# First trip of the engine loops peeled off in the query, key/value, output-projection and feed-forward phases

A Trainium2 kernel in raw Bass, reviewed for correctness before it was run.

## The reference

~~~python
import numpy as np
import jax
import jax.numpy as jnp
def _softmax(x, axis=-1):
    return jax.nn.softmax(x, axis=axis)
def _gelu(x):
    return jax.nn.gelu(x, approximate=True)
def _silu(x):
    return jax.nn.silu(x)
def _sigmoid(x):
    return jax.nn.sigmoid(x)
def _layernorm(x, axis=-1, eps=1e-05):
    m = jnp.mean(x, axis=axis, keepdims=True)
    v = jnp.var(x, axis=axis, keepdims=True)
    return (x - m) / jnp.sqrt(v + eps)
def _scatter_add(tgt, idx, src, axis=0):
    return tgt.at[idx].add(src)
def _segment_sum(src, seg, n):
    return jax.ops.segment_sum(src, seg, n)
kernel_name = 'mk_xattn_ffn_d1_seqx_r4_bdc1bd'
def setup_inputs(seed: int=0):
    np.random.seed(seed)
    _w = jnp.asarray
    def _rec_inputs():
        import jax
        import jax.numpy as jnp
        _rk = jax.random.key(seed)
        x = 7.22e-05 + 1 * jax.random.normal(jax.random.fold_in(_rk, 1), (4, 512, 512), jnp.float32)
        _lenS = 512 - jax.random.randint(jax.random.fold_in(_rk, 7), (4,), 0, max(1, 512 // 4) + 1, jnp.int32)
        _lenS2 = 1601 - jax.random.randint(jax.random.fold_in(_rk, 8), (4,), 0, max(1, 1601 // 4) + 1, jnp.int32)
        _ctx_2048P = jax.random.normal(jax.random.fold_in(_rk, 11), (4, 16, 512), jnp.float32)
        _ctx_2048c = jax.random.dirichlet(jax.random.fold_in(_rk, 511), 0.3 * jnp.ones((16,), jnp.float32), (4, 1601))
        _ctx_2048t = jnp.einsum('bsk,bkd->bsd', _ctx_2048c, _ctx_2048P)
        _ctx_2048t = _ctx_2048t * jax.lax.rsqrt(jnp.mean(jnp.square(_ctx_2048t)) + 1e-12) * 0.953939
        ctx_2048 = -0.000514642 + 1.00011 * (_ctx_2048t + 0.3 * jax.random.normal(jax.random.fold_in(_rk, 611), (4, 1601, 512), jnp.float32))
        return (x, ctx_2048)
    x, ctx_2048 = _rec_inputs()
    def _L0_xattn_setup():
        import jax, jax.numpy as jnp
        import numpy as np
        D_MODEL = 512
        NUM_HEADS = 16
        HEAD_DIM = D_MODEL // NUM_HEADS
        def _fq_sym(x, axis):
            s = jnp.max(jnp.abs(x), axis=axis, keepdims=True) / 127.0
            s = jnp.maximum(s, 1e-08)
            q = jnp.clip(jnp.round(x / s), -127.0, 127.0) * s
            return x + jax.lax.stop_gradient(q - x)
        def _fq_unsigned(x, axis):
            s = jnp.max(x, axis=axis, keepdims=True) / 255.0
            s = jnp.maximum(s, 1e-08)
            q = jnp.clip(jnp.round(x / s), 0.0, 255.0) * s
            return x + jax.lax.stop_gradient(q - x)
        key = jax.random.key(seed)
        ks = jax.random.split(key, 8)
        B, N, M, C = (2, 512, 128, D_MODEL)
        return {'x': jax.random.normal(ks[0], (B, N, C), jnp.float32), 'cond': jax.random.normal(ks[1], (B, M, C), jnp.float32), 'Wq': jax.random.normal(ks[2], (C, C), jnp.float32) * 0.02, 'bq': jnp.zeros((C,), jnp.float32), 'Wkv': jax.random.normal(ks[3], (C, 2 * C), jnp.float32) * 0.02, 'bkv': jnp.zeros((2 * C,), jnp.float32), 'Wp': jax.random.normal(ks[4], (C, C), jnp.float32) * 0.02, 'bp': jnp.zeros((C,), jnp.float32)}
    _L0_xattn_all = _L0_xattn_setup()
    _L0_xattn_in = {k: v for k, v in _L0_xattn_all.items() if k in ('Wq', 'bq', 'Wkv', 'bkv', 'Wp', 'bp')}
    del _L0_xattn_all
    def _L0_ffn_setup():
        import jax, jax.numpy as jnp
        import numpy as np
        BLOCK = 32
        BITS = 8
        def bf16_round(x):
            return x.astype(jnp.bfloat16).astype(jnp.float32)
        def mx_quant(x):
            s = x.shape
            xb = x.reshape(s[:-1] + (s[-1] // BLOCK, BLOCK))
            amax = jnp.max(jnp.abs(xb), axis=-1, keepdims=True)
            shared_exp = jnp.floor(jnp.log2(jnp.where(amax > 0, amax, 1.0)))
            scale = jnp.exp2(shared_exp - (BITS - 2))
            q = jnp.clip(jnp.round(xb / scale), -2.0 ** (BITS - 1), 2.0 ** (BITS - 1) - 1) * scale
            q = jnp.where(amax > 0, q, 0.0).reshape(s)
            return x + jax.lax.stop_gradient(q - x)
        def mx_linear(x, W, b):
            y = jnp.einsum('btk,ok->bto', mx_quant(x), mx_quant(W))
            return bf16_round(y + b)
        def mx_layernorm(x, w, b, eps=1e-05):
            mu = jnp.mean(x, axis=-1, keepdims=True)
            var = jnp.mean(jnp.square(x - mu), axis=-1, keepdims=True)
            return bf16_round((x - mu) * jax.lax.rsqrt(var + eps) * w + b)
        def mx_gelu(x):
            c = jnp.float32(0.7978845608028654)
            return bf16_round(0.5 * x * (1.0 + jnp.tanh(c * (x + 0.044715 * x * x * x))))
        key = jax.random.key(seed)
        ks = jax.random.split(key, 5)
        B, S, H = (2, 512, 512)
        inputs = jax.random.normal(ks[0], (B, S, H), dtype=jnp.float32)
        ln_w = jnp.ones((H,), dtype=jnp.float32)
        ln_b = jnp.zeros((H,), dtype=jnp.float32)
        W1 = jax.random.normal(ks[1], (4 * H, H), dtype=jnp.float32) * (1.0 / np.sqrt(H))
        b1 = jnp.zeros((4 * H,), dtype=jnp.float32)
        W2 = jax.random.normal(ks[2], (H, 4 * H), dtype=jnp.float32) * (1.0 / np.sqrt(4 * H))
        b2 = jnp.zeros((H,), dtype=jnp.float32)
        return {'inputs': inputs, 'ln_w': ln_w, 'ln_b': ln_b, 'W1': W1, 'b1': b1, 'W2': W2, 'b2': b2}
    _L0_ffn_all = _L0_ffn_setup()
    _L0_ffn_in = {k: v for k, v in _L0_ffn_all.items() if k in ('ln_w', 'ln_b', 'W1', 'b1', 'W2', 'b2')}
    del _L0_ffn_all
    return {'x': x, 'ctx_2048': ctx_2048, 'L0_xattn_Wq': _L0_xattn_in['Wq'], 'L0_xattn_bq': _L0_xattn_in['bq'], 'L0_xattn_Wkv': _L0_xattn_in['Wkv'], 'L0_xattn_bkv': _L0_xattn_in['bkv'], 'L0_xattn_Wp': _L0_xattn_in['Wp'], 'L0_xattn_bp': _L0_xattn_in['bp'], 'L0_ffn_ln_w': _L0_ffn_in['ln_w'], 'L0_ffn_ln_b': _L0_ffn_in['ln_b'], 'L0_ffn_W1': _L0_ffn_in['W1'], 'L0_ffn_b1': _L0_ffn_in['b1'], 'L0_ffn_W2': _L0_ffn_in['W2'], 'L0_ffn_b2': _L0_ffn_in['b2']}
def reference(x, ctx_2048, L0_xattn_Wq, L0_xattn_bq, L0_xattn_Wkv, L0_xattn_bkv, L0_xattn_Wp, L0_xattn_bp, L0_ffn_ln_w, L0_ffn_ln_b, L0_ffn_W1, L0_ffn_b1, L0_ffn_W2, L0_ffn_b2):
    import jax
    import jax.numpy as jnp
    def _L0_xattn_ref(x, cond, Wq, bq, Wkv, bkv, Wp, bp):
        import jax, jax.numpy as jnp
        import numpy as np
        D_MODEL = 512
        NUM_HEADS = 16
        HEAD_DIM = D_MODEL // NUM_HEADS
        def _fq_sym(x, axis):
            s = jnp.max(jnp.abs(x), axis=axis, keepdims=True) / 127.0
            s = jnp.maximum(s, 1e-08)
            q = jnp.clip(jnp.round(x / s), -127.0, 127.0) * s
            return x + jax.lax.stop_gradient(q - x)
        def _fq_unsigned(x, axis):
            s = jnp.max(x, axis=axis, keepdims=True) / 255.0
            s = jnp.maximum(s, 1e-08)
            q = jnp.clip(jnp.round(x / s), 0.0, 255.0) * s
            return x + jax.lax.stop_gradient(q - x)
        B, N, C = x.shape
        H, hd = (NUM_HEADS, HEAD_DIM)
        q = (x @ Wq + bq).reshape(1, B * N, H, hd)
        kv = (cond @ Wkv + bkv).reshape(1, -1, 2, H, hd)
        k, v = (kv[:, :, 0], kv[:, :, 1])
        scale = 1.0 / np.sqrt(hd).astype(np.float32)
        q = jnp.transpose(q * scale, (0, 2, 1, 3))
        k = jnp.transpose(k, (0, 2, 1, 3))
        v = jnp.transpose(v, (0, 2, 1, 3))
        q = _fq_sym(q, axis=-1)
        k = _fq_sym(k, axis=-1)
        v = _fq_sym(v, axis=2)
        attn = jnp.einsum('bhqd,bhkd->bhqk', q, k)
        attn = jax.nn.softmax(attn.astype(jnp.float32), axis=-1)
        attn = _fq_unsigned(attn, axis=-1)
        out = jnp.einsum('bhqk,bhkd->bhqd', attn, v)
        out = jnp.transpose(out, (0, 2, 1, 3)).reshape(B, N, C)
        return out @ Wp + bp
    def _L0_ffn_ref(inputs, ln_w, ln_b, W1, b1, W2, b2):
        import jax, jax.numpy as jnp
        import numpy as np
        BLOCK = 32
        BITS = 8
        def bf16_round(x):
            return x.astype(jnp.bfloat16).astype(jnp.float32)
        def mx_quant(x):
            s = x.shape
            xb = x.reshape(s[:-1] + (s[-1] // BLOCK, BLOCK))
            amax = jnp.max(jnp.abs(xb), axis=-1, keepdims=True)
            shared_exp = jnp.floor(jnp.log2(jnp.where(amax > 0, amax, 1.0)))
            scale = jnp.exp2(shared_exp - (BITS - 2))
            q = jnp.clip(jnp.round(xb / scale), -2.0 ** (BITS - 1), 2.0 ** (BITS - 1) - 1) * scale
            q = jnp.where(amax > 0, q, 0.0).reshape(s)
            return x + jax.lax.stop_gradient(q - x)
        def mx_linear(x, W, b):
            y = jnp.einsum('btk,ok->bto', mx_quant(x), mx_quant(W))
            return bf16_round(y + b)
        def mx_layernorm(x, w, b, eps=1e-05):
            mu = jnp.mean(x, axis=-1, keepdims=True)
            var = jnp.mean(jnp.square(x - mu), axis=-1, keepdims=True)
            return bf16_round((x - mu) * jax.lax.rsqrt(var + eps) * w + b)
        def mx_gelu(x):
            c = jnp.float32(0.7978845608028654)
            return bf16_round(0.5 * x * (1.0 + jnp.tanh(c * (x + 0.044715 * x * x * x))))
        x = bf16_round(inputs)
        residual = bf16_round(inputs)
        h = mx_layernorm(x, ln_w, ln_b)
        h = mx_linear(h, W1, b1)
        h = mx_gelu(h)
        h = mx_linear(h, W2, b2)
        return bf16_round(residual + h)
    x = x + _L0_xattn_ref(_layernorm(x, axis=-1), ctx_2048, L0_xattn_Wq, L0_xattn_bq, L0_xattn_Wkv, L0_xattn_bkv, L0_xattn_Wp, L0_xattn_bp)
    x = x + _L0_ffn_ref(_layernorm(x, axis=-1), L0_ffn_ln_w, L0_ffn_ln_b, L0_ffn_W1, L0_ffn_b1, L0_ffn_W2, L0_ffn_b2)
    return x
_drawn_inputs = setup_inputs
def setup_inputs(seed=0):
    import zlib
    import numpy as np
    out = dict(_drawn_inputs(seed))
    spreads = {'L0_xattn_bq': (0.0, 2.0),
     'L0_xattn_bkv': (0.0, 0.1),
     'L0_xattn_bp': (0.0, 0.1),
     'L0_ffn_ln_w': (1.0, 0.2),
     'L0_ffn_ln_b': (0.0, 0.1),
     'L0_ffn_b1': (0.0, 0.1),
     'L0_ffn_b2': (0.0, 0.1)}
    factors = {'L0_xattn_Wq': 7.623}
    for name, (base, spread) in spreads.items():
        noise = np.random.default_rng([zlib.crc32(name.encode()), seed]).standard_normal(out[name].shape)
        drawn = base * np.exp(spread * noise) if base else spread * noise
        out[name] = jnp.asarray(drawn.astype(out[name].dtype))
    for name, factor in factors.items():
        out[name] = (out[name] * factor).astype(out[name].dtype)
    return out
~~~

## The kernel before

This version passed the check below.

Parts that the change does not touch are left out, as marked.

~~~python
import math
from contextlib import ExitStack
import concourse.bass as bass
from concourse import mybir
F32 = mybir.dt.float32
BF16 = mybir.dt.bfloat16
FP16 = mybir.dt.float16
I32 = mybir.dt.int32
ALU = mybir.AluOpType
ACT = mybir.ActivationFunctionType
AX = mybir.AxisListType
ds = bass.ds
P = 128
BANK = 512
ROUND = 1.5 * 2.0 ** 23
EPS = 1e-5
TINY_SCALE = 1e-8
MX = 32
MX_FLOOR = 2.0 ** -119
class Steps:
    def __init__(self, eng, sem, base=0):
        self.eng, self.sem, self.value = eng, sem, base
# ... lines 23 to 28 left out
class Phase:
# ... lines 30 to 36 left out
    def sb(self, name, shape, dt=F32):
        return self.stack.enter_context(self.nc.sbuf_tensor(f"{self.name}_{name}", shape, dt))
    def ps(self, name, shape, dt=F32):
        return self.stack.enter_context(self.nc.psum_tensor(f"{self.name}_{name}", shape, dt))
    def sem(self, name):
        return self.stack.enter_context(self.nc.semaphore(f"{self.name}_{name}"))
# ... lines 43 to 56 left out
def make_identities(nc, ident, ident16, identf):
    with Phase(nc, "ident") as ph:
# ... lines 59 to 61 left out
        def _(pool):
# ... lines 63 to 65 left out
            for m in (ident, ident16, identf):
                nc.gpsimd.affine_select(out=m[:], in_=m[:], compare_op=ALU.not_equal, fill=1.0, base=0,
                                        pattern=[[-1, P]], channel_multiplier=1).then_inc(done, 1)
            pool.wait_ge(done, 3)
def project_queries(nc, A, identf, ident, qscale, neg_qscale, q_dram):
    T, C, H, HD = A.T, A.C, A.H, A.HD
    NT, CC = T // P, C // P
    LOADS = 4
    with Phase(nc, "q") as ph:
# ... lines 75 to 91 left out
        var_ready, root_ready = ph.sem("var_ready"), ph.sem("root_ready")
        steps_sem = ph.sem("vector_steps")
        xn_ready, xT_ready, xT_copied = ph.sem("xn_ready"), ph.sem("xT_ready"), ph.sem("xT_copied")
        q_ready, q_taken = ph.sem("q_ready"), ph.sem("q_taken")
# ... lines 96 to 114 left out
        def _(dve):
            dve.wait_ge(x_loaded, 16 * LOADS)
            with dve.Fori(0, NT) as t:
                nc.vector.bn_stats(stats[:, t, :], x[:, t, :]).then_inc(steps_sem, 1)
            dve.wait_ge(steps_sem, NT)
            steps = Steps(dve, steps_sem, NT)
            join_moments(nc, steps, stats[:], mean[:], var_eps[:], rec[:], C)
            nc.vector.tensor_scalar(var_eps[:], var_eps[:], EPS, None, ALU.add).then_inc(var_ready, 1)
# ... lines 123 to 128 left out
            steps.then_wait(nc.vector.reciprocal(rstd[:], rec[:]))
            base = steps.value
            def normalise(t):
                nc.vector.tensor_scalar(xn[:, t % 2, :], x[:, t, :], mean[:, ds(t, 1)], rstd[:, ds(t, 1)],
                                        ALU.subtract, ALU.mult).then_inc(xn_ready, 1)
            def quantise(t):
                steps = Steps(dve, steps_sem, t * 6 + base)
                dve.wait_ge(qi_ready, t)
                dve.wait_ge(q_ready, t + 1)
                nc.vector.tensor_tensor(qf[:], ps_q[:, t % 2, :], bq[:], ALU.add).then_inc(q_taken, 1)
                dve.wait_ge(q_taken, t + 1)
                steps.then_wait(nc.vector.tensor_reduce(amax[:], qh, AX.X, ALU.max, apply_absolute_value=True))
                steps.then_wait(nc.vector.tensor_scalar(amax[:], amax[:], HD ** -0.5, 1.0 / 127.0,
                                                        ALU.mult, ALU.mult))
                nc.vector.tensor_scalar(neg_qscale[:, t, :], amax[:], TINY_SCALE, -1.0, ALU.max, ALU.mult)
                nc.vector.tensor_scalar(qscale[:, t, :], amax[:], TINY_SCALE, None, ALU.max)
                steps.then_wait(nc.vector.tensor_scalar(inv[:], amax[:], TINY_SCALE, None, ALU.max))
                steps.then_wait(nc.vector.reciprocal(inv[:], inv[:]))
                steps.then_wait(nc.vector.tensor_scalar(inv[:], inv[:], HD ** -0.5, None, ALU.mult))
                steps.then_wait(nc.vector.tensor_tensor(qh, qh, over(inv[:], HD), ALU.mult))
                dve.wait_ge(qiT_ready, t)
                nc.vector.tensor_scalar(qi[:], qf[:], ROUND, ROUND, ALU.add, ALU.subtract).then_inc(qi_ready, 1)
            normalise(0)
            normalise(1)
            dve.wait_ge(w_loaded, 32)
            with dve.Fori(0, NT - 2) as t:
                dve.wait_ge(xT_ready, t + 1)
                normalise(t + 2)
                quantise(t)
            quantise(NT - 2)
            quantise(NT - 1)
        @block.scalar
        def _(act):
            act.wait_ge(var_ready, 1)
            nc.scalar.activation(root[:], var_eps[:], ACT.Sqrt).then_inc(root_ready, 1)
            def copy_x(t):
                act.wait_ge(xT_ready, t + 1)
                nc.scalar.activation(xnT[:, t % 2], ps_x[:], ACT.Copy).then_inc(xT_copied, 1)
            def copy_q(t):
                act.wait_ge(q_stored, t * 16)
                act.wait_ge(qiT_ready, t + 1)
                nc.scalar.activation(qiT[:, t % 2], ps_t[:], ACT.Copy).then_inc(qiT_copied, 1)
            copy_x(0)
            copy_x(1)
            with act.Fori(0, NT - 2) as t:
                act.wait_ge(q_ready, t + 1)
                copy_x(t + 2)
                copy_q(t)
            copy_q(NT - 2)
            copy_q(NT - 1)
        @block.tensor
        def _(pe):
            def turn_x(t, u):
                pe.wait_ge(xn_ready, t + 1)
                pe.wait_ge(xT_copied, t)
                for j in range(CC):
                    last = nc.tensor.transpose(ps_x[:, j, :], xn[:, u, j * P:(j + 1) * P], identf[:])
                last.then_inc(xT_ready, 1)
            def project(t, u):
                pe.wait_ge(xT_copied, t + 1)
                for j in range(CC):
                    last = nc.tensor.matmul(ps_q[:, u, :], xnT[:, u, j, :], wq[:, j, :],
                                            start=(j == 0), stop=(j == CC - 1))
                last.then_inc(q_ready, 1)
            def turn_q(t):
                pe.wait_ge(qi_ready, t + 1)
                pe.wait_ge(qiT_copied, t)
                for j in range(CC):
                    last = nc.tensor.transpose(ps_t[:, j, :], qi[:, j * P:(j + 1) * P], ident[:])
                last.then_inc(qiT_ready, 1)
            pe.wait_ge(w_loaded, 32)
            for t in range(2):
                turn_x(t, t)
                project(t, t)
            with pe.Fori(0, NT // 2 - 1) as i:
                for u in range(2):
                    t = 2 * i + u
                    turn_x(t + 2, u)
                    pe.wait_ge(q_taken, t + 1)
                    project(t + 2, u)
                    turn_q(t)
            turn_q(NT - 2)
            turn_q(NT - 1)
def mx_quantise(nc, steps, work, power, top, magic, source, out):
    blocks = lambda ap: ap.rearrange("p (b k) -> p b k", k=MX)
    steps.then_wait(nc.vector.tensor_reduce(power, blocks(source), AX.X, ALU.max, apply_absolute_value=True))
    steps.then_wait(nc.vector.tensor_scalar(power, power, MX_FLOOR, None, ALU.max))
    bits = power.bitcast(I32)
    steps.then_wait(nc.vector.tensor_scalar(bits, bits, 0x7F800000, None, ALU.bitwise_and))
    nc.vector.tensor_scalar(top, power, 127.0 / 64.0, None, ALU.mult)
    steps.then_wait(nc.vector.tensor_scalar(magic, power, ROUND / 64.0, None, ALU.mult))
    steps.then_wait(nc.vector.tensor_tensor(blocks(work), blocks(source), over(magic, MX), ALU.add))
    steps.then_wait(nc.vector.tensor_tensor(blocks(work), blocks(work), over(magic, MX), ALU.subtract))
    return nc.vector.tensor_tensor(blocks(out), blocks(work), over(top, MX), ALU.min)
def quantise_ffn_weights(nc, A, ident, w1_dram, w2_dram):
    C, F = A.C, A.F
    CC, FC = C // P, F // P
    N = FC * C
    B = N // MX
    with Phase(nc, "w") as ph:
        w = [ph.sb("w1", [P, N]), ph.sb("w2", [P, N])]
        wi = [ph.sb("w1i", [P, N], BF16), ph.sb("w2i", [P, N], BF16)]
        wT = [ph.sb("w1T", [P, N], BF16), ph.sb("w2T", [P, N], BF16)]
        power = ph.sb("power", [P, 2, B])
        magic = ph.sb("magic", [P, 2, B])
        top = ph.sb("top", [P, 2, B])
        GROUP = 8
        ps_t = ph.ps("ps_t", [P, 4, GROUP, P], BF16)
        loaded = [ph.sem("w1_loaded"), ph.sem("w2_loaded")]
        steps_sem = ph.sem("vector_steps")
        wi_ready, turned, copied, stored = (ph.sem(n) for n in ("wi_ready", "turned", "copied", "stored"))
        tiles = [(0, i * C + j * P, j * F + i * P) for j in range(CC) for i in range(FC)] + \
# ... lines 241 to 254 left out
        def _(dve):
            steps = Steps(dve, steps_sem)
            for m in range(2):
                dve.wait_ge(loaded[m], 16)
# ... lines 259 to 261 left out
        def _(pe):
            for g, group in enumerate(groups):
                pe.wait_ge(wi_ready, group[0][0] + 1)
                if g >= 4:
                    pe.wait_ge(copied, g - 3)
                for n, (m, src, _dst) in enumerate(group):
                    last = nc.tensor.transpose(ps_t[:, g % 4, n, :], wi[m][:, src:src + P], ident[:])
                last.then_inc(turned, 1)
        @block.scalar
        def _(act):
            for g, group in enumerate(groups):
                m, _src, dst = group[0]
                act.wait_ge(turned, g + 1)
                nc.scalar.activation(wT[m][:, dst:dst + GROUP * P].rearrange("p (n k) -> p n k", k=P),
                                     ps_t[:, g % 4], ACT.Copy).then_inc(copied, 1)
def project_keys_values(nc, A, identf, ident, v32, vmax, k_dram):
    K, C, H, HD = A.K, A.C, A.H, A.HD
    CC = C // P
    NT = -(-K // P)
    FULL = K // P
    REST = K - FULL * P
    GROUP = 5
    GROUPS = FULL // GROUP
    assert NT == FULL + 1 and FULL % GROUP == 0 and GROUPS % 2 == 0
    with Phase(nc, "kv") as ph:
        wkv = ph.sb("wkv", [P, CC, 2 * C])
# ... lines 288 to 304 left out
        c_loaded = ph.sem("ctx_loaded")
        steps_sem = ph.sem("vector_steps")
        cT_ready, cT_copied = ph.sem("cT_ready"), ph.sem("cT_copied")
        k_ready, k_taken, v_ready, v_taken = (ph.sem(n) for n in ("k_ready", "k_taken", "v_ready", "v_taken"))
# ... lines 309 to 314 left out
        def rows(t):
            return REST if isinstance(t, int) and t == FULL else P
        def heads(ap):
            return ap.rearrange("p (h d) -> p h d", d=HD)
        @block.sync
        def _(sp):
# ... lines 321 to 332 left out
            load(1)
            with sp.Fori(0, GROUPS // 2 - 1) as i:
                for gu in range(2):
                    g = 2 * i + gu
# ... lines 337 to 340 left out
                    store(g, gu)
            sp.wait_ge(c_loaded, 16 * GROUPS)
            sp.wait_ge(cT_ready, GROUP * (GROUPS - 1))
            sp.dma_start(ctx[0:REST, GROUPS % 2, 0, :], A.ctx[FULL * P:K, :]).then_inc(c_loaded, 16)
            store(GROUPS - 2, 0)
            store(GROUPS - 1, 1)
            sp.wait_ge(kT_copied, NT)
            sp.dma_start(k_cols[:, :, FULL * P:K], stage[:, 0, :, 0:REST]).then_inc(k_stored[0], 16)
            sp.wait_ge(k_stored[0], 16 * (GROUPS // 2 + 1))
            sp.wait_ge(k_stored[1], 16 * (GROUPS // 2))
        @block.gpsimd
        def _(pool):
            def low_part(t):
                r = rows(t)
                pool.wait_ge(mid_ready, t + 1)
                nc.gpsimd.tensor_tensor(parts[0:r, 2, :], rest1[0:r, :], parts[0:r, 1, :],
                                        ALU.subtract).then_inc(lo_ready, 1)
            with pool.Fori(0, FULL) as t:
                low_part(t)
            low_part(FULL)
        @block.tensor
        def _(pe):
# ... lines 363 to 383 left out
            def turn_parts(t):
# ... lines 385 to 390 left out
                last.then_inc(kT_ready, 1)
            def group(g, gu, first=False):
                for i in range(GROUP):
                    t = g * GROUP + i
# ... lines 395 to 399 left out
            turn_ctx(0, 0, 0)
            group(0, 0, first=True)
            with pe.Fori(0, GROUPS // 2 - 1) as i:
                group(2 * i + 1, 1)
                group(2 * i + 2, 0)
            group(GROUPS - 1, 1)
            project(FULL, 0)
            turn_parts(FULL - 1)
            turn_parts(FULL)
        @block.vector
        def _(dve):
            nc.vector.memset(vmax[:], 0.0).then_inc(vmax_done, 1)
            dve.wait_ge(w_loaded, 32)
            def split(t):
                r = rows(t)
                steps = Steps(dve, steps_sem, t * 5)
                dve.wait_ge(k_ready, t + 1)
                nc.vector.tensor_tensor(kf[0:r, :], ps_k[0:r, t % 2, :], bkv[0:r, 0:C], ALU.add).then_inc(k_taken, 1)
                dve.wait_ge(k_taken, t + 1)
                steps.then_wait(nc.vector.tensor_reduce(amax[0:r, :], heads(kf[0:r, :]), AX.X, ALU.max,
                                                        apply_absolute_value=True))
                steps.then_wait(nc.vector.tensor_scalar(kscale[0:r, :], amax[0:r, :], 1.0 / 127.0, TINY_SCALE,
                                                        ALU.mult, ALU.max))
                steps.then_wait(nc.vector.reciprocal(inv[0:r, :], kscale[0:r, :]))
                steps.then_wait(nc.vector.tensor_tensor(heads(kf[0:r, :]), heads(kf[0:r, :]),
                                                        over(inv[0:r, :], HD), ALU.mult))
                steps.then_wait(nc.vector.tensor_scalar(kf[0:r, :], kf[0:r, :], ROUND, ROUND,
                                                        ALU.add, ALU.subtract))
                nc.vector.tensor_tensor(heads(kq[0:r, :]), heads(kf[0:r, :]), over(kscale[0:r, :], HD),
                                        ALU.mult).then_inc(kq_ready, 1)
                dve.wait_ge(v_ready, t + 1)
                nc.vector.tensor_tensor(v32[0:r, t, :], ps_v[0:r, t % 2, :], bkv[0:r, C:2 * C],
                                        ALU.add).then_inc(v_taken, 1)
                dve.wait_ge(kq_ready, t + 1)
                dve.wait_ge(hi_ready, t + 1)
                dve.wait_ge(lo_ready, t)
                nc.vector.tensor_tensor(rest1[0:r, :], kq[0:r, :], parts[0:r, 0, :],
                                        ALU.subtract).then_inc(rest_ready, 1)
                dve.wait_ge(vabs_ready, t + 1)
                dve.wait_ge(vmax_done, t + 1)
                nc.vector.tensor_tensor(vmax[0:r, :], vmax[0:r, :], vabs[0:r, :], ALU.max).then_inc(vmax_done, 1)
            with dve.Fori(0, FULL) as t:
                split(t)
            split(FULL)
        @block.scalar
        def _(act):
            def copy_c(t):
                act.wait_ge(cT_ready, t + 1)
                nc.scalar.activation(ctxT[:, t % 2, :, 0:rows(t)], ps_c[:, :, 0:rows(t)],
                                     ACT.Copy).then_inc(cT_copied, 1)
            def parts_of(t):
                r = rows(t)
                act.wait_ge(kq_ready, t + 1)
                act.wait_ge(kT_ready, t)
                nc.scalar.activation(parts[0:r, 0, :], kq[0:r, :], ACT.Copy).then_inc(hi_ready, 1)
                act.wait_ge(v_taken, t + 1)
                act.wait_ge(vmax_done, t + 1)
                nc.scalar.activation(vabs[0:r, :], v32[0:r, t, :], ACT.Abs).then_inc(vabs_ready, 1)
                act.wait_ge(rest_ready, t + 1)
                nc.scalar.activation(parts[0:r, 1, :], rest1[0:r, :], ACT.Copy).then_inc(mid_ready, 1)
            def copy_parts(t, slot, col):
                r = rows(t)
                act.wait_ge(kT_ready, t + 1)
                nc.scalar.activation(stage[:, slot, 0:8, col:col + r], ps_t[:, 0, :, 0:r], ACT.Copy)
                nc.scalar.activation(stage[:, slot, 8:12, col:col + r], ps_t[:, 1, 0:4, 0:r],
                                     ACT.Copy).then_inc(kT_copied, 1)
            def group(half, gu, last=False):
                g = 2 * half + gu
                act.wait_ge(k_stored[gu], half * 16)
                for i in range(GROUP):
                    t = g * GROUP + i
                    parts_of(t)
                    if not (last and i == GROUP - 1):
                        copy_c(t + 2)
                    copy_parts(t, gu, i * P)
            copy_c(0)
            copy_c(1)
            with act.Fori(0, GROUPS // 2 - 1) as half:
                group(half, 0)
                group(half, 1)
            group(GROUPS // 2 - 1, 0)
            group(GROUPS // 2 - 1, 1, last=True)
            parts_of(FULL)
            act.wait_ge(k_stored[0], 16 * (GROUPS // 2))
            copy_parts(FULL, 0, 0)
def quantise_values(nc, A, v32, v_scale, v_int):
    K, C = A.K, A.C
    NT = -(-K // P)
    FULL = K // P
    REST = K - FULL * P
    GROUP = 5
    with Phase(nc, "v") as ph:
        inv = ph.sb("inv", [P, C])
        reduced, steps_sem = ph.sem("reduced"), ph.sem("vector_steps")
        scaled_ready, rounded = ph.sem("scaled_ready"), ph.sem("rounded")
        block = ph.block()
        @block.gpsimd
        def _(pool):
            nc.gpsimd.partition_all_reduce(v_scale[:], v_scale[:], P, bass.bass_isa.ReduceOp.max).then_inc(reduced, 1)
        @block.vector
        def _(dve):
            steps = Steps(dve, steps_sem)
            steps.then_wait(nc.vector.memset(v_int[:, FULL, :], 0.0))
            dve.wait_ge(reduced, 1)
            steps.then_wait(nc.vector.tensor_scalar(v_scale[:], v_scale[:], 1.0 / 127.0, TINY_SCALE,
# ... lines 505 to 515 left out
            scale(0)
            with dve.Fori(0, FULL // GROUP - 1) as g:
                scale(g + 1)
                round_(g)
            round_(FULL // GROUP - 1)
            steps.then_wait(nc.vector.tensor_tensor(v32[0:REST, FULL, :], v32[0:REST, FULL, :], inv[0:REST, :],
                                                    ALU.mult))
            steps.then_wait(nc.vector.tensor_scalar(v_int[0:REST, FULL, :], v32[0:REST, FULL, :], ROUND, ROUND,
                                                    ALU.add, ALU.subtract))
def attention(nc, A, ident16, arena, q_dram, k_dram, qscale, neg_qscale, v_int, v_scale, attn):
    T, K, C, H, HD = A.T, A.K, A.C, A.H, A.HD
    QT = T // P
    ROWS = H * QT
    KT = -(-K // P)
    NCH = 7
# ... lines 531 to 534 left out
    CHUNK = 2 * BANK
    assert sum(tiles) == KT and max(size) <= CHUNK and sum(size) == K
    PAIR = 2 * NCH
    LAG = 9
    OFFSET = 1024.0
    ON_ACT = (1, 3, 5)
# ... lines 541 to 552 left out
    with Phase(nc, "a") as ph:
# ... lines 554 to 569 left out
        z_ready = ph.sem("z_ready")
        o_taken, pad_done, steps_sem = ph.sem("o_taken"), ph.sem("pad_done"), ph.sem("vector_steps")
        sp_passed = ph.sem("sp_passed")
        act_passed = ph.sem("act_passed")
        pool_passed = ph.sem("pool_passed")
        block = ph.block()
        NA = len(ON_ACT)
# ... lines 577 to 608 left out
        def _(pe):
            def scores(pair, s, skip_wait=False):
# ... lines 611 to 622 left out
                last.then_inc(scores_ready, 1)
            def turn(pair, s):
                chunk = late(pair, s, LAG)
                if chunk is None:
# ... lines 627 to 652 left out
            def pair_of_rows(pair):
                for s in range(PAIR):
# ... lines 655 to 657 left out
                    scores(pair, s, skip_wait=isinstance(pair, int) and pair == 0 and s < 2)
                    turn(pair, s)
                    values(pair, s)
            PP = QT // 2
# ... lines 662 to 672 left out
            for s in range(LAG + 1):
                if s < LAG:
                    turn(ROWS // 2, s)
                values(ROWS // 2, s)
        @block.vector
        def _(dve):
# ... lines 679 to 731 left out
            dve.wait_ge(z_ready, ROWS)
            steps = Steps(dve, steps_sem)
            dve.wait_ge(o_taken, ROWS)
            steps.then_wait(nc.vector.tensor_reduce(zinv[:], z255[:], AX.X, ALU.add))
# ... lines 736 to 781 left out
        def _(pool):
            nc.gpsimd.memset(n16[:, 3, size[NCH - 1]:CHUNK], OFFSET).then_inc(pad_done, 1)
            pool.wait_ge(pad_done, 1)
            def quantise(row, u, first=False):
                pool.wait_ge(factor_ready, row + 1)
                if not first:
# ... lines 788 to 792 left out
                for c in range(NCH):
# ... lines 794 to 799 left out
                    nc.gpsimd.tensor_scalar(n16[:, slot, 0:size[c]], e[:, u, start[c]:start[c] + size[c]],
                                            factor255[:, u, c:c + 1], OFFSET, ALU.mult,
                                            ALU.add).then_inc(rounded, 1)
            quantise(0, 0, first=True)
            quantise(1, 1, first=True)
            with pool.Fori(1, ROWS // 2) as pair:
                for u in range(2):
                    quantise(pair * 2 + u, u)
def project_and_normalise(nc, A, identf, ident, attn, v_scale, x1, resid, hT):
    T, C = A.T, A.C
    NT, CC, B = T // P, C // P, C // MX
    with Phase(nc, "o") as ph:
# ... lines 812 to 828 left out
        p_ready, x1_ready = ph.sem("p_ready"), ph.sem("x1_ready")
        resid_ready, steps_sem = ph.sem("resid_ready"), ph.sem("vector_steps")
        var_ready, root_ready = ph.sem("var_ready"), ph.sem("root_ready")
        hq_ready, hT_ready, hT_copied = ph.sem("hq_ready"), ph.sem("hT_ready"), ph.sem("hT_copied")
# ... lines 833 to 867 left out
            add_bias(NT // 2 - 1)
        @block.tensor
        def _(pe):
            def turn(t, u):
                pe.wait_ge(scaled_ready, t + 1)
                for j in range(CC):
                    last = nc.tensor.transpose(ps_a[:, u, j, :], scaled[:, u, j * P:(j + 1) * P], identf[:])
                last.then_inc(aT_ready, 1)
            def project(t, u):
                pe.wait_ge(aT_copied, t + 1)
                for j in range(CC):
                    last = nc.tensor.matmul(ps_p[:, u, :], aT[:, u, j, :], wp[:, j, :],
                                            start=(j == 0), stop=(j == CC - 1))
                last.then_inc(p_ready, 1)
            pe.wait_ge(w_loaded, 64)
            for t in range(2):
                turn(t, t)
            for t in range(2):
                project(t, t)
            with pe.Fori(0, NT // 2 - 1) as i:
                for u in range(2):
                    t = 2 * i + u
                    turn(t + 2, u)
                    pe.wait_ge(x1_ready, t + 1)
                    project(t + 2, u)
            with pe.Fori(0, NT) as t:
                pe.wait_ge(hq_ready, t + 1)
                pe.wait_ge(hT_copied, t)
                for j in range(CC):
                    last = nc.tensor.transpose(ps_h[:, j, :], hq[:, j * P:(j + 1) * P], ident[:])
                last.then_inc(hT_ready, 1)
        @block.scalar
        def _(act):
            def copy(t):
                act.wait_ge(aT_ready, t + 1)
                nc.scalar.activation(aT[:, t % 2], ps_a[:, t % 2], ACT.Copy).then_inc(aT_copied, 1)
            copy(0)
            copy(1)
            with act.Fori(0, NT - 2) as t:
                act.wait_ge(p_ready, t + 1)
                copy(t + 2)
            for n in range(2):
                act.wait_ge(var_ready, n + 1)
                nc.scalar.activation(root[:, n, :], var_eps[:, n, :], ACT.Sqrt).then_inc(root_ready, 1)
            with act.Fori(0, NT) as t:
                act.wait_ge(hT_ready, t + 1)
                nc.scalar.activation(hT[:, :, ds(t * P, P)], ps_h[:], ACT.Copy).then_inc(hT_copied, 1)
        @block.vector
        def _(dve):
            def moments(n, base):
                steps = Steps(dve, steps_sem, base)
                join_moments(nc, steps, stats[:, n], mean[:, n, :], var_eps[:, n, :], rec[:, n, :], C)
                nc.vector.tensor_scalar(var_eps[:, n, :], var_eps[:, n, :], EPS, None, ALU.add).then_inc(var_ready, 1)
                dve.wait_ge(var_ready, n + 1)
                dve.wait_ge(root_ready, n + 1)
                a, r = rec[:, n, :], root[:, n, :]
                steps.then_wait(nc.vector.reciprocal(a, r))
# ... lines 925 to 929 left out
            with dve.Fori(0, NT) as t:
# ... lines 931 to 933 left out
                dve.wait_ge(x1_ready, t + 1)
                nc.vector.bn_stats(stats[:, 0, t, :], x1[:, t, :]).then_inc(steps_sem, 1)
            dve.wait_ge(steps_sem, NT)
            base = moments(0, NT)
            with dve.Fori(0, NT) as t:
                nc.vector.tensor_scalar(resid[:, t, :], x1[:, t, :], mean[:, 0, ds(t, 1)], rstd[:, 0, ds(t, 1)],
                                        ALU.subtract, ALU.mult).then_inc(resid_ready, 1)
                dve.wait_ge(resid_ready, t + 1)
                nc.vector.bn_stats(stats[:, 1, t, :], resid[:, t, :]).then_inc(steps_sem, 1)
            dve.wait_ge(steps_sem, base + NT)
            base = moments(1, base + NT)
            dve.wait_ge(w_loaded, 64)
            with dve.Fori(0, NT) as t:
                steps = Steps(dve, steps_sem, t * 9 + base)
                steps.then_wait(nc.vector.tensor_scalar(hf[:], resid[:, t, :], mean[:, 1, ds(t, 1)],
                                                        rstd[:, 1, ds(t, 1)], ALU.subtract, ALU.mult))
# ... lines 950 to 954 left out
def feed_forward(nc, A, ident, x1, resid, hT, w1T, w2T, w1_dram, w2_dram, out):
    T, C, F = A.T, A.C, A.F
    NT, CC, FC, B = T // P, C // P, F // P, F // MX
    NB = F // BANK
    with Phase(nc, "f") as ph:
        BR = 96
# ... lines 961 to 974 left out
        ps_y = ph.ps("ps_y", [P, C])
        w_loaded, steps_sem = ph.sem("w_loaded"), ph.sem("vector_steps")
        parts_ready, pre_ready, pre_done = ph.sem("parts_ready"), ph.sem("pre_ready"), ph.sem("pre_done")
        g_ready, gq_ready, gT_ready, gT_copied = (ph.sem(n) for n in ("g_ready", "gq_ready", "gT_ready", "gT_copied"))
# ... lines 979 to 993 left out
        def _(pe):
            w1 = w1T.rearrange("p (j o) -> p j o", o=F)
            w2 = w2T.rearrange("p (j o) -> p j o", o=C)
            def up(t):
                for n in range(NB):
                    nc.tensor.matmul(ps_h[:, n, :], ones[:], parts[:, n * BANK:(n + 1) * BANK], start=True, stop=False)
                    for j in range(CC):
                        last = nc.tensor.matmul(ps_h[:, n, :], hT[:, j, ds(t * P, P)],
                                                w1[:, j, n * BANK:(n + 1) * BANK], start=False, stop=(j == CC - 1))
                last.then_inc(pre_ready, 1)
            def down(t):
                pe.wait_ge(gq_ready, t + 1)
                pe.wait_ge(gT_copied, t)
                for j in range(FC):
                    last = nc.tensor.transpose(ps_g[:, j // 8, j % 8, :], gq[:, j * P:(j + 1) * P], ident[:])
                last.then_inc(gT_ready, 1)
                pe.wait_ge(y_taken, t)
                nc.tensor.matmul(ps_y[:], ones[:], parts[:, F:F + C], start=True, stop=False)
                pe.wait_ge(gT_copied, t + 1)
                for j in range(FC):
                    last = nc.tensor.matmul(ps_y[:], gT[:, j, :], w2[:, j, :], start=False, stop=(j == FC - 1))
                last.then_inc(y_ready, 1)
            pe.wait_ge(w_loaded, 64)
            pe.wait_ge(parts_ready, 1)
            up(0)
            with pe.Fori(0, NT - 1) as t:
                pe.wait_ge(pre_done, t + 1)
                up(t + 1)
                down(t)
            down(NT - 1)
        @block.scalar
        def _(act):
            def activate(t):
                act.wait_ge(g_ready, t)
                act.wait_ge(pre_ready, t + 1)
                nc.scalar.activation(pre[:], ps_h[:].rearrange("p n k -> p (n k)"), ACT.Copy).then_inc(pre_done, 1)
                act.wait_ge(pre_done, t + 1)
                nc.scalar.activation(g[:, t % 2, :], pre[:], ACT.Gelu_apprx_tanh).then_inc(g_ready, 1)
            def copy(t):
                act.wait_ge(gT_ready, t + 1)
                act.wait_ge(y_ready, t)
                nc.scalar.activation(gT[:], ps_g[:].rearrange("p a b k -> p (a b) k"), ACT.Copy).then_inc(gT_copied, 1)
            activate(0)
            with act.Fori(0, NT - 1) as t:
                act.wait_ge(gq_ready, t)
                activate(t + 1)
                copy(t)
            copy(NT - 1)
        @block.vector
        def _(dve):
            steps = Steps(dve, steps_sem)
            dve.wait_ge(w_loaded, 64)
            steps.then_wait(nc.vector.memset(ones[:], 1.0))
            steps.then_wait(nc.vector.memset(parts[:], 0.0))
            steps.then_wait(nc.vector.tensor_copy(hi[:], bias[:]))
            steps.then_wait(nc.vector.tensor_tensor(bias[:], bias[:], hi[:], ALU.subtract))
            steps.then_wait(nc.vector.tensor_copy(mid[:], bias[:]))
            steps.then_wait(nc.vector.tensor_tensor(lo[:], bias[:], mid[:], ALU.subtract))
            nc.vector.tensor_copy(parts[0:1, :], hi[0:1, :])
            nc.vector.tensor_copy(parts[32:33, :], mid[32:33, :])
            nc.vector.tensor_copy(parts[64:65, :], lo[64:65, :]).then_inc(parts_ready, 1)
            base = steps.value
            def quantise(t, steps):
                dve.wait_ge(g_ready, t + 1)
                dve.wait_ge(gT_ready, t)
                mx_quantise(nc, steps, work[:], power[:], top[:], magic[:], g[:, t % 2, :], gq[:]).then_inc(gq_ready, 1)
            def output(t, steps):
                dve.wait_ge(y_ready, t + 1)
                nc.vector.tensor_copy(y[:], ps_y[:]).then_inc(y_taken, 1)
                dve.wait_ge(y_taken, t + 1)
                steps.then_wait(nc.vector.tensor_tensor(y[:], y[:], resid[:, t, :], ALU.add))
                dve.wait_ge(o_stored, t * 16)
                nc.vector.tensor_tensor(o[:, t % 2, :], x1[:, t, :], y[:], ALU.add).then_inc(o_ready, 1)
            quantise(0, steps)
            with dve.Fori(0, NT - 1) as t:
                turn = Steps(dve, steps_sem, t * 7 + (base + 6))
                quantise(t + 1, turn)
                output(t, turn)
            dve.wait_ge(o_ready, NT - 1)
            output(NT - 1, Steps(dve, steps_sem, (NT - 1) * 7 + (base + 6)))
def build(nc, A, out):
    T, K, C, F, H = A.T, A.K, A.C, A.F, A.H
    NT = T // P
    NK = -(-K // P)
    q_dram = nc.dram_tensor("q_transposed", (C, T), BF16, kind="Internal").ap()
    k_dram = nc.dram_tensor("k_parts_transposed", (3, C, K), BF16, kind="Internal").ap()
    w1_dram = nc.dram_tensor("w1_transposed", (P, F * C // P), BF16, kind="Internal").ap()
    w2_dram = nc.dram_tensor("w2_transposed", (P, F * C // P), BF16, kind="Internal").ap()
    with ExitStack() as stack:
        def sb(name, shape, dt=F32):
            return stack.enter_context(nc.sbuf_tensor(name, shape, dt))
        ident, ident16, identf = sb("ident", [P, P], BF16), sb("ident16", [P, P], FP16), sb("identf", [P, P])
        make_identities(nc, ident, ident16, identf)
        quantise_ffn_weights(nc, A, ident, w1_dram, w2_dram)
        qscale, neg_qscale = sb("qscale", [P, NT, H]), sb("neg_qscale", [P, NT, H])
        project_queries(nc, A, identf, ident, qscale, neg_qscale, q_dram)
        v_scale = sb("v_scale", [P, C])
        arena = sb("arena", [P, NK * C])
        v32 = arena[:].rearrange("p (t c) -> p t c", c=C)
        project_keys_values(nc, A, identf, ident, v32, v_scale, k_dram)
        with ExitStack() as attn_scope:
            attn = attn_scope.enter_context(nc.sbuf_tensor("attn", [P, NT, C], F32))
            with nc.sbuf_tensor("v_int", [P, NK, C], BF16) as v_int:
# ... lines 1097 to 1109 left out
_INS = ["x", "ctx_2048", "L0_xattn_Wq", "L0_xattn_bq", "L0_xattn_Wkv", "L0_xattn_bkv", "L0_xattn_Wp", "L0_xattn_bp",
# ... lines 1111 to 1125 left out
def kernel(**inputs):
# ... lines 1127 to 1132 left out
    for name in _INS:
        a = _np.ascontiguousarray(inputs[name])
        arrays[f"in_{name}_dram"] = a
        tensors[name] = nc.dram_tensor(f"in_{name}_dram", a.shape, _mybir.dt.from_np(a.dtype),
                                       kind="ExternalInput").ap()
    shape = inputs["x"].shape
    out = nc.dram_tensor("out_0_dram", shape, _mybir.dt.float32, kind="ExternalOutput").ap()
# ... lines 1140 to 1143 left out
~~~

## The change

Several per-engine `Fori` loops now emit their first trip as straight-line code and start the hardware loop at 1. Loop bodies become small functions (`turn`, `turn_h`) that are called once with a Python 0 and then with the loop register. In the first trip, indices, buffer parities and semaphore targets become constants, and many of the waits become waits for 0. The order of work on each engine, the buffers and the semaphore protocol are meant to stay as they were.

~~~diff
--- before.py
+++ after.py
@@ -150,12 +150,15 @@
                 nc.vector.tensor_scalar(qi[:], qf[:], ROUND, ROUND, ALU.add, ALU.subtract).then_inc(qi_ready, 1)
             normalise(0)
             normalise(1)
             dve.wait_ge(w_loaded, 32)
-            with dve.Fori(0, NT - 2) as t:
+            def turn(t):
                 dve.wait_ge(xT_ready, t + 1)
                 normalise(t + 2)
                 quantise(t)
+            turn(0)
+            with dve.Fori(1, NT - 2) as t:
+                turn(t)
             quantise(NT - 2)
             quantise(NT - 1)
         @block.scalar
         def _(act):
@@ -169,12 +172,15 @@
                 act.wait_ge(qiT_ready, t + 1)
                 nc.scalar.activation(qiT[:, t % 2], ps_t[:], ACT.Copy).then_inc(qiT_copied, 1)
             copy_x(0)
             copy_x(1)
-            with act.Fori(0, NT - 2) as t:
+            def turn(t):
                 act.wait_ge(q_ready, t + 1)
                 copy_x(t + 2)
                 copy_q(t)
+            turn(0)
+            with act.Fori(1, NT - 2) as t:
+                turn(t)
             copy_q(NT - 2)
             copy_q(NT - 1)
         @block.tensor
         def _(pe):
@@ -199,15 +205,18 @@
             pe.wait_ge(w_loaded, 32)
             for t in range(2):
                 turn_x(t, t)
                 project(t, t)
-            with pe.Fori(0, NT // 2 - 1) as i:
+            def turn(i):
                 for u in range(2):
                     t = 2 * i + u
                     turn_x(t + 2, u)
                     pe.wait_ge(q_taken, t + 1)
                     project(t + 2, u)
                     turn_q(t)
+            turn(0)
+            with pe.Fori(1, NT // 2 - 1) as i:
+                turn(i)
             turn_q(NT - 2)
             turn_q(NT - 1)
 def mx_quantise(nc, steps, work, power, top, magic, source, out):
     blocks = lambda ap: ap.rearrange("p (b k) -> p b k", k=MX)
@@ -437,9 +446,10 @@
                                         ALU.subtract).then_inc(rest_ready, 1)
                 dve.wait_ge(vabs_ready, t + 1)
                 dve.wait_ge(vmax_done, t + 1)
                 nc.vector.tensor_tensor(vmax[0:r, :], vmax[0:r, :], vabs[0:r, :], ALU.max).then_inc(vmax_done, 1)
-            with dve.Fori(0, FULL) as t:
+            split(0)
+            with dve.Fori(1, FULL) as t:
                 split(t)
             split(FULL)
         @block.scalar
         def _(act):
@@ -473,9 +483,11 @@
                         copy_c(t + 2)
                     copy_parts(t, gu, i * P)
             copy_c(0)
             copy_c(1)
-            with act.Fori(0, GROUPS // 2 - 1) as half:
+            group(0, 0)
+            group(0, 1)
+            with act.Fori(1, GROUPS // 2 - 1) as half:
                 group(half, 0)
                 group(half, 1)
             group(GROUPS // 2 - 1, 0)
             group(GROUPS // 2 - 1, 1, last=True)
@@ -889,14 +901,17 @@
                     t = 2 * i + u
                     turn(t + 2, u)
                     pe.wait_ge(x1_ready, t + 1)
                     project(t + 2, u)
-            with pe.Fori(0, NT) as t:
+            def turn_h(t):
                 pe.wait_ge(hq_ready, t + 1)
                 pe.wait_ge(hT_copied, t)
                 for j in range(CC):
                     last = nc.tensor.transpose(ps_h[:, j, :], hq[:, j * P:(j + 1) * P], ident[:])
                 last.then_inc(hT_ready, 1)
+            turn_h(0)
+            with pe.Fori(1, NT) as t:
+                turn_h(t)
         @block.scalar
         def _(act):
             def copy(t):
                 act.wait_ge(aT_ready, t + 1)
@@ -1015,12 +1030,15 @@
                 last.then_inc(y_ready, 1)
             pe.wait_ge(w_loaded, 64)
             pe.wait_ge(parts_ready, 1)
             up(0)
-            with pe.Fori(0, NT - 1) as t:
+            def turn(t):
                 pe.wait_ge(pre_done, t + 1)
                 up(t + 1)
                 down(t)
+            turn(0)
+            with pe.Fori(1, NT - 1) as t:
+                turn(t)
             down(NT - 1)
         @block.scalar
         def _(act):
             def activate(t):
@@ -1033,12 +1051,15 @@
                 act.wait_ge(gT_ready, t + 1)
                 act.wait_ge(y_ready, t)
                 nc.scalar.activation(gT[:], ps_g[:].rearrange("p a b k -> p (a b) k"), ACT.Copy).then_inc(gT_copied, 1)
             activate(0)
-            with act.Fori(0, NT - 1) as t:
+            def turn(t):
                 act.wait_ge(gq_ready, t)
                 activate(t + 1)
                 copy(t)
+            turn(0)
+            with act.Fori(1, NT - 1) as t:
+                turn(t)
             copy(NT - 1)
         @block.vector
         def _(dve):
             steps = Steps(dve, steps_sem)
@@ -1064,12 +1085,15 @@
                 steps.then_wait(nc.vector.tensor_tensor(y[:], y[:], resid[:, t, :], ALU.add))
                 dve.wait_ge(o_stored, t * 16)
                 nc.vector.tensor_tensor(o[:, t % 2, :], x1[:, t, :], y[:], ALU.add).then_inc(o_ready, 1)
             quantise(0, steps)
-            with dve.Fori(0, NT - 1) as t:
-                turn = Steps(dve, steps_sem, t * 7 + (base + 6))
-                quantise(t + 1, turn)
-                output(t, turn)
+            def turn(t):
+                steps = Steps(dve, steps_sem, t * 7 + (base + 6))
+                quantise(t + 1, steps)
+                output(t, steps)
+            turn(0)
+            with dve.Fori(1, NT - 1) as t:
+                turn(t)
             dve.wait_ge(o_ready, NT - 1)
             output(NT - 1, Steps(dve, steps_sem, (NT - 1) * 7 + (base + 6)))
 def build(nc, A, out):
     T, K, C, F, H = A.T, A.K, A.C, A.F, A.H
~~~

## The check

The check is the build for the chip, then a run in the instruction-level simulator with its race detector on. The run must end, and the outputs must be finite and agree with the reference within bounds. The ways it can end:

A. it passes
B. a data race: two accesses to the same memory (SBUF, PSUM or DRAM) that nothing orders, a PSUM bank conflict among them
C. a semaphore race: a wait that different increments can meet, or an increment or clear that is not ordered with a wait and can change what the wait sees
D. deadlock or hang: instructions wait on each other for ever, whether the build finds the cycle, the simulator stops, or the run times out
E. NaN or inf turns up in an output or on the way
F. wrong values: finite, but they differ from the reference by more than the check allows
G. a read of memory that was never written or still holds another tile's data, or an access out of bounds
H. the build refuses the kernel: no space, an operand or instruction that the hardware rules do not allow, or a check of the builder such as low-precision accumulation
I. the chip stops the program with an error

## The review, before the run

The change can fail in four ways: a trip lost or repeated, a step counter restarted at the wrong base, a body that behaves differently for an integer index, or an ordering that came only from entering the loop.

**Trip counts.** T = 2048 gives NT = 16, and K = 6404 gives FULL = 50, REST = 4, GROUPS = 10.
- Query vector and scalar loops: 0, then `Fori(1, NT - 2)` covers 1..13. The tails 14 and 15 are unchanged.
- Query tensor loop: `turn(0)`, then i = 1..6. These are the same 7 pairs, and `project` still ends at t = 15.
- Key/value vector loop: `split(0)`, 1..49, then `split(FULL)`, which is 51 in all.
- Key/value scalar loop: both groups of half 0, halves 1..3, then half 4. That is 10 groups, and `copy_c` still reaches 50.
- `turn_h`: 0, then 1..15. Feed-forward loops: 0, then 1..14, with the tail 15.

The producers that were not touched (sync, gpsimd and the key/value tensor loop among them) therefore meet the same totals.

**Step counters.**
- Query `quantise` has six `then_wait` calls and base `t * 6 + base`, so trip 0 starts at `base`, the value already reached by the waited `reciprocal(rstd[:], rec[:])`.
- `split` has five calls and base `t * 5`.
- In feed-forward, `quantise(0, steps)` takes the counter to base + 6. `turn(0)` builds `Steps(dve, steps_sem, t * 7 + (base + 6))` and uses six plus one, so trip 1 starts at base + 13, as its formula says. `steps` inside `turn` is a local name and does not disturb the outer one.

**Orderings at the removed loop entry.** The prologue and trip 0 are now adjacent. The skill page "VectorE: DVE Perf Modes" says program order does not make a same-engine read-after-write safe.
- `xn` slot 0: `normalise(2)` follows `dve.wait_ge(xT_ready, t + 1)`, so transpose 0 has finished.
- `xnT` slot 0: `copy_x(2)` follows `act.wait_ge(q_ready, t + 1)`.
- `ps_x`: `turn_x(2, 0)` waits for `xT_copied` ≥ 2. `ps_q` slot 0 waits for `q_taken` ≥ 1.
- `vmax`: the memset increments `vmax_done`, and `split(0)` waits for 1 before the max. The scalar engine also waits for 1 before writing `vabs`.
- `ctxT` slot 0: `copy_c(2)` follows `parts_of(0)`, whose `kq_ready` and `v_taken` waits imply that both projections of tile 0 are complete.
- `pre`: `activate(1)` waits for `g_ready` ≥ 1 before overwriting what Gelu read.
- `ps_h`: `up(1)` waits for `pre_done` ≥ 1.
- `gq`, `work`, `top`: `quantise(1)` waits for `gT_ready` ≥ 1, which implies that the final min of block 0 is done.
- `y`: reuse in trip 1 comes after the step waits of `quantise(2)`. The last reuse keeps `dve.wait_ge(o_ready, NT - 1)`.

**Waits for zero.** `qi_ready`, `qiT_ready`, `q_stored`, `k_stored[gu]`, `hT_copied`, `y_taken`, `y_ready`, `gq_ready` and `o_stored` now get a constant 0. The passing version already emitted such waits, as in `turn_x(0, 0)` with `pe.wait_ge(xT_copied, t)` and `activate(0)` with `act.wait_ge(g_ready, t)`. They never block.

**Indices and names.** Integer t already went through `quantise(NT - 2)`, `copy_q(NT - 2)`, `group(GROUPS // 2 - 1, 0)` and `output(NT - 1, ...)`. `rows(0)` returns P, because the test is `t == FULL`. A loop that starts at 1 already exists in `pool.Fori(1, ROWS // 2)`. `turn_h` avoids the existing `turn(t, u)`, and the other new `turn` functions collide with nothing shown in their own engine functions.

**Memory and numerics.** No tile, bank, dtype, matmul start flag or arithmetic changes. The `start=True` flags are in the same places, so accumulation is unaffected.

The feed-forward vector loop deserves the least trust, since it combines a moved step base with reuse of `y` and `top`. Its numbers close. The remaining risk is in lines not shown and in builder handling of the new control flow.

A 94%, B 2%, C 1%, D 1%, E 0%, F 0.5%, G 0.5%, H 1%, I 0%

Forecast: A.

## The result

The version passed the check.

## Which parts matter

Each of these was run through the same check:

- the change without its part at lines 154 to 158 (from `with dve.Fori(0, NT - 2) as t:`) of the kernel before: passed the check
- the change without its part at lines 1037 to 1071 (from `with act.Fori(0, NT - 1) as t:`) of the kernel before: passed the check

## Why

The change moves trip 0 of nine engine-side loops out of the hardware loop. It adds no buffer, semaphore or arithmetic. It holds for three reasons: each trip still runs once, each counter formula already described trip 0, and every ordering traced here is carried by a semaphore inside the body rather than by loop entry.

**Trips.** With T = 2048, NT is 16. The query vector engine runs 0, then 1..13 from `with dve.Fori(1, NT - 2) as t:`, then 14 and 15. The query tensor loop runs pair 0 and pairs 1..6, so `project(t + 2, u)` still ends at tile 15. With K = 6404, FULL is 50 and GROUPS is 10. The scalar engine does half 0 in two calls, halves 1..3 in the loop and half 4 after it. A start left at 0 would run trip 0 twice. In the query vector loop that would make step waits targets already met, so they would order nothing, and would raise `xn_ready` and `qi_ready` too far (not run).

**Step bases.** Query `quantise` contains six `then_wait` calls and starts from `t * 6 + base`. `split` contains five and starts from `t * 5`. In feed-forward, `quantise(0, steps)` uses six. `steps = Steps(dve, steps_sem, t * 7 + (base + 6))` therefore begins the peeled trip at the value already reached, and trip 1 begins seven later, at base + 13. Dropping the `+ 6` would make those waits pass early, so the add and subtract on `work` would no longer be ordered (not run).

**Reuse next to the prologue.** Before `normalise(2)` overwrites slot 0 of `xn`, `dve.wait_ge(xT_ready, t + 1)` requires the transpose of tile 0. Before `copy_x(2)` overwrites slot 0 of `xnT`, `act.wait_ge(q_ready, t + 1)` requires projection 0. Before `project(2, 0)`, `pe.wait_ge(q_taken, t + 1)` protects the first half of `ps_q`. In feed-forward, `pe.wait_ge(pre_done, t + 1)` protects `ps_h` before `up(1)`, and `act.wait_ge(g_ready, t)` protects `pre` before `activate(1)`. `dve.wait_ge(gT_ready, t)` protects `gq` before `quantise(1)`. Each of these waits sits in the function body, so it is emitted in both the peeled and the looped form.

**Python integers.** `rows(t)` returns REST only for an integer equal to FULL. The peeled calls pass integers 0..11 to it, so they get P. Parities such as `t % 2` fold to constants. In feed-forward, the assignment to `steps` inside `turn(t)` is local and leaves the outer counter alone.

**What the leave-out runs show.** With the part at lines 154 to 158 left out, only the query vector loop is unpeeled, while its scalar and tensor partners stay peeled; that passed. With the part at lines 1037 to 1071 left out, the feed-forward scalar and vector loops are unpeeled beside a peeled tensor loop; that passed too. So in these phases the engines need not peel together, which fits with the semaphores being the only link between them. Neither part is needed for the pass.

The key/value parts, the `turn_h` part and the remaining query and feed-forward parts were not left out separately (not run). No timing is shown, so the evidence does not say what the peeling gains or costs. Several sync and pool blocks are not printed; their agreement with these counts rests on the pass.

## On a chip

The pass says nothing about speed: the peeled trips lengthen the instruction streams, and the skill page "Advanced Engine Details and Errata" gives an instruction cache line of 256 instructions with only two lines. What that costs in fetch time on a chip is not shown. The protocol itself rests on the code, where the cross-engine orderings traced here are waits on named semaphores.

## The review in hindsight

The review forecast A and was right. The deciding step was its section on "Orderings at the removed loop entry", which took buffers reused around the peeled trip one by one and found a wait that orders each. The step arithmetic, "uses six plus one, so trip 1 starts at base + 13, as its formula says", closed the other serious suspicion. Most of both can be confirmed from the printed lines, and the two leave-out runs agree with them.

One small flaw is that the list of waits that become 0 is incomplete. It leaves out `qiT_copied` in `turn_q(0)`, `gT_copied` in `down(0)`, and `lo_ready` and `kT_ready` in the key/value phase. These are harmless for the reason the review gave for the others: a wait for 0 never blocks, and the loop form waited for 0 on its first trip too.

## What to carry to other kernels

When a loop's first trip is peeled, recount the trips, then check that any counter computed from the trip number equals the value the prologue really leaves at trip 0. For each buffer that trip 0's compute instructions reuse after the prologue, pairs of TensorE instructions apart, find the wait or explicit drain that orders the two, in the prologue or inside the body. In both leave-out runs here a peeled engine worked beside a looped one, and the kernel passed. Also check every place where the body tests for a Python integer, since the peeled call now passes that test and may take that branch.
